# Residual loads of the edge-aggregation stage: their own semaphores and their own pipeline step on the sync engine

A Trainium2 kernel in raw Bass, reviewed for correctness before it was run.

## The reference

~~~python
import numpy as np
import jax
import jax.numpy as jnp
def _softmax(x, axis=-1):
    return jax.nn.softmax(x, axis=axis)
def _gelu(x):
    return jax.nn.gelu(x, approximate=True)
def _silu(x):
    return jax.nn.silu(x)
def _sigmoid(x):
    return jax.nn.sigmoid(x)
def _layernorm(x, axis=-1, eps=1e-05):
    m = jnp.mean(x, axis=axis, keepdims=True)
    v = jnp.var(x, axis=axis, keepdims=True)
    return (x - m) / jnp.sqrt(v + eps)
def _scatter_add(tgt, idx, src, axis=0):
    return tgt.at[idx].add(src)
def _segment_sum(src, seg, n):
    return jax.ops.segment_sum(src, seg, n)
kernel_name = 'mk_gnn_preln_d4_gnn_r64_3e697e'
def setup_inputs(seed: int=0):
    np.random.seed(seed)
    _w = jnp.asarray
    def _rec_inputs():
        import jax
        import jax.numpy as jnp
        _gk = jax.random.key(seed)
        x = -0.0001006 + 1 * jax.random.normal(jax.random.fold_in(_gk, 1), (50000, 96), jnp.float32)
        src = jax.random.randint(jax.random.fold_in(_gk, 2), (25000,), 0, 50000, jnp.int32)
        dst = jax.random.randint(jax.random.fold_in(_gk, 3), (25000,), 0, 50000, jnp.int32)
        _o = jnp.argsort(dst, stable=True)
        src = src[_o]
        dst = dst[_o]
        edge_attr_64 = 0.000189758 + 1.00013 * jax.random.normal(jax.random.fold_in(_gk, 12), (25000, 64), jnp.float32)
        edge_weight = jax.random.uniform(jax.random.fold_in(_gk, 14), (25000,), jnp.float32, 0.0, 0.999998)
        return (x, src, dst, edge_attr_64, edge_weight)
    x, src, dst, edge_attr_64, edge_weight = _rec_inputs()
    def _L0_gnn_setup():
        import jax, jax.numpy as jnp
        import numpy as np
        N_NODES = 50000
        N_EDGES = 12500
        D = 96
        def _gcn_conv(x, src, dst, ew, W, b):
            n = x.shape[0]
            loop = jnp.arange(n)
            src_a = jnp.concatenate([src, loop])
            dst_a = jnp.concatenate([dst, loop])
            w_a = jnp.concatenate([ew, jnp.ones((n,), ew.dtype)])
            deg = jax.ops.segment_sum(w_a, dst_a, num_segments=n)
            dis = jnp.where(deg > 0, jax.lax.rsqrt(deg), jnp.zeros_like(deg))
            norm = dis[src_a] * w_a * dis[dst_a]
            h = x @ W
            msg = h[src_a] * norm[:, None]
            out = jax.ops.segment_sum(msg, dst_a, num_segments=n)
            return out + b
        key = jax.random.key(seed)
        ks = jax.random.split(key, 10)
        x = jax.random.normal(ks[0], (N_NODES, D), dtype=jnp.float32)
        edge_index = jax.random.randint(ks[1], (2, N_EDGES), 0, N_NODES, dtype=jnp.int64)
        edge_weight = jax.random.uniform(ks[2], (N_EDGES,), dtype=jnp.float32)
        s = 1.0 / np.sqrt(D)
        W1 = jax.random.uniform(ks[3], (D, D), jnp.float32, -s, s)
        b1 = jnp.zeros((D,), jnp.float32)
        W2 = jax.random.uniform(ks[4], (D, D), jnp.float32, -s, s)
        b2 = jnp.zeros((D,), jnp.float32)
        W3 = jax.random.uniform(ks[5], (D, D), jnp.float32, -s, s)
        b3 = jnp.zeros((D,), jnp.float32)
        return {'x': x, 'edge_index': edge_index, 'edge_weight': edge_weight, 'W1': W1, 'b1': b1, 'W2': W2, 'b2': b2, 'W3': W3, 'b3': b3}
    _L0_gnn_all = _L0_gnn_setup()
    _L0_gnn_in = {k: v for k, v in _L0_gnn_all.items() if k in ('W1', 'b1', 'W2', 'b2', 'W3', 'b3')}
    del _L0_gnn_all
    def _L1_gnn_setup():
        import jax, jax.numpy as jnp
        import numpy as np
        N_NODES = 50000
        N_EDGES = 12500
        DIM = 96
        HEADS = 4
        LAYERS = 3
        NEG_SLOPE = 0.2
        def _gat_layer(x, src, dst, W, a_src, a_dst, b):
            N = x.shape[0]
            H, C = a_src.shape
            h = (x @ W).reshape(N, H, C)
            alpha_s = jnp.einsum('nhc,hc->nh', h, a_src)
            alpha_d = jnp.einsum('nhc,hc->nh', h, a_dst)
            e = jax.nn.leaky_relu(alpha_s[src] + alpha_d[dst], NEG_SLOPE)
            m = jax.ops.segment_max(e, dst, num_segments=N)
            m = jnp.where(jnp.isfinite(m), m, 0.0)
            ex = jnp.exp(e - m[dst])
            den = jax.ops.segment_sum(ex, dst, num_segments=N)
            alpha = ex / (den[dst] + 1e-16)
            msg = h[src] * alpha[:, :, None]
            out = jax.ops.segment_sum(msg, dst, num_segments=N)
            return out.reshape(N, H * C) + b
        key = jax.random.key(seed)
        ks = jax.random.split(key, 6)
        C = DIM // HEADS
        x = jax.random.normal(ks[0], (N_NODES, DIM), dtype=jnp.float32)
        edge_index = jax.random.randint(ks[1], (2, N_EDGES), 0, N_NODES, dtype=jnp.int32)
        W = jax.random.normal(ks[2], (LAYERS, DIM, DIM), dtype=jnp.float32) * (1.0 / np.sqrt(DIM))
        att_src = jax.random.normal(ks[3], (LAYERS, HEADS, C), dtype=jnp.float32) * (1.0 / np.sqrt(C))
        att_dst = jax.random.normal(ks[4], (LAYERS, HEADS, C), dtype=jnp.float32) * (1.0 / np.sqrt(C))
        bias = jnp.zeros((LAYERS, DIM), dtype=jnp.float32)
        return {'x': x, 'edge_index': edge_index, 'W': W, 'att_src': att_src, 'att_dst': att_dst, 'bias': bias}
    _L1_gnn_all = _L1_gnn_setup()
    _L1_gnn_in = {k: v for k, v in _L1_gnn_all.items() if k in ('W', 'att_src', 'att_dst', 'bias')}
    del _L1_gnn_all
    def _L2_gnn_setup():
        import jax, jax.numpy as jnp
        import numpy as np
        N_NODES = 50000
        N_EDGES = 12500
        D_MODEL = 96
        HEADS = 4
        key = jax.random.key(seed)
        ks = jax.random.split(key, 6)
        scale = 1.0 / np.sqrt(D_MODEL)
        return {'embeds': jax.random.normal(ks[0], (N_NODES, D_MODEL), dtype=jnp.float32), 'qW': jax.random.normal(ks[1], (D_MODEL, D_MODEL), dtype=jnp.float32) * scale, 'kW': jax.random.normal(ks[2], (D_MODEL, D_MODEL), dtype=jnp.float32) * scale, 'vW': jax.random.normal(ks[3], (D_MODEL, D_MODEL), dtype=jnp.float32) * scale, 'rows': jax.random.randint(ks[4], (N_EDGES,), 0, N_NODES, dtype=jnp.int32), 'cols': jax.random.randint(ks[5], (N_EDGES,), 0, N_NODES, dtype=jnp.int32)}
    _L2_gnn_all = _L2_gnn_setup()
    _L2_gnn_in = {k: v for k, v in _L2_gnn_all.items() if k in ('qW', 'kW', 'vW')}
    del _L2_gnn_all
    def _L3_gnn_setup():
        import jax, jax.numpy as jnp
        import numpy as np
        N, E = (50000, 12500)
        NODE_DIM, EDGE_DIM = (96, 64)
        IN_DIM = 2 * NODE_DIM + EDGE_DIM
        key = jax.random.key(seed)
        k = jax.random.split(key, 7)
        h = jax.random.normal(k[0], (N, NODE_DIM), dtype=jnp.float32)
        edge_index = jax.random.randint(k[1], (2, E), 0, N, dtype=jnp.int64)
        edge_attr = jax.random.normal(k[2], (E, EDGE_DIM), dtype=jnp.float32)
        s = 1.0 / np.sqrt(IN_DIM)
        W_e = jax.random.uniform(k[3], (IN_DIM, NODE_DIM), jnp.float32, -s, s)
        b_e = jax.random.uniform(k[4], (NODE_DIM,), jnp.float32, -s, s)
        W_n = jax.random.uniform(k[5], (IN_DIM, NODE_DIM), jnp.float32, -s, s)
        b_n = jax.random.uniform(k[6], (NODE_DIM,), jnp.float32, -s, s)
        return {'h': h, 'edge_index': edge_index, 'edge_attr': edge_attr, 'W_e': W_e, 'b_e': b_e, 'W_n': W_n, 'b_n': b_n}
    _L3_gnn_all = _L3_gnn_setup()
    _L3_gnn_in = {k: v for k, v in _L3_gnn_all.items() if k in ('W_e', 'b_e', 'W_n', 'b_n')}
    del _L3_gnn_all
    return {'x': x, 'src': src, 'dst': dst, 'edge_attr_64': edge_attr_64, 'edge_weight': edge_weight, 'L0_gnn_W1': _L0_gnn_in['W1'], 'L0_gnn_b1': _L0_gnn_in['b1'], 'L0_gnn_W2': _L0_gnn_in['W2'], 'L0_gnn_b2': _L0_gnn_in['b2'], 'L0_gnn_W3': _L0_gnn_in['W3'], 'L0_gnn_b3': _L0_gnn_in['b3'], 'L1_gnn_W': _L1_gnn_in['W'], 'L1_gnn_att_src': _L1_gnn_in['att_src'], 'L1_gnn_att_dst': _L1_gnn_in['att_dst'], 'L1_gnn_bias': _L1_gnn_in['bias'], 'L2_gnn_qW': _L2_gnn_in['qW'], 'L2_gnn_kW': _L2_gnn_in['kW'], 'L2_gnn_vW': _L2_gnn_in['vW'], 'L3_gnn_W_e': _L3_gnn_in['W_e'], 'L3_gnn_b_e': _L3_gnn_in['b_e'], 'L3_gnn_W_n': _L3_gnn_in['W_n'], 'L3_gnn_b_n': _L3_gnn_in['b_n']}
def reference(x, src, dst, edge_attr_64, edge_weight, L0_gnn_W1, L0_gnn_b1, L0_gnn_W2, L0_gnn_b2, L0_gnn_W3, L0_gnn_b3, L1_gnn_W, L1_gnn_att_src, L1_gnn_att_dst, L1_gnn_bias, L2_gnn_qW, L2_gnn_kW, L2_gnn_vW, L3_gnn_W_e, L3_gnn_b_e, L3_gnn_W_n, L3_gnn_b_n):
    import jax
    import jax.numpy as jnp
    def _L0_gnn_ref(x, edge_index, edge_weight, W1, b1, W2, b2, W3, b3):
        import jax, jax.numpy as jnp
        import numpy as np
        N_NODES = 50000
        N_EDGES = 12500
        D = 96
        def _gcn_conv(x, src, dst, ew, W, b):
            n = x.shape[0]
            loop = jnp.arange(n)
            src_a = jnp.concatenate([src, loop])
            dst_a = jnp.concatenate([dst, loop])
            w_a = jnp.concatenate([ew, jnp.ones((n,), ew.dtype)])
            deg = jax.ops.segment_sum(w_a, dst_a, num_segments=n)
            dis = jnp.where(deg > 0, jax.lax.rsqrt(deg), jnp.zeros_like(deg))
            norm = dis[src_a] * w_a * dis[dst_a]
            h = x @ W
            msg = h[src_a] * norm[:, None]
            out = jax.ops.segment_sum(msg, dst_a, num_segments=n)
            return out + b
        src, dst = (edge_index[0], edge_index[1])
        h = _gcn_conv(x, src, dst, edge_weight, W1, b1)
        h = jax.nn.relu(h)
        h = _gcn_conv(h, src, dst, edge_weight, W2, b2)
        h = jax.nn.relu(h)
        h = _gcn_conv(h, src, dst, edge_weight, W3, b3)
        return h
    def _L1_gnn_ref(x, edge_index, W, att_src, att_dst, bias):
        import jax, jax.numpy as jnp
        import numpy as np
        N_NODES = 50000
        N_EDGES = 12500
        DIM = 96
        HEADS = 4
        LAYERS = 3
        NEG_SLOPE = 0.2
        def _gat_layer(x, src, dst, W, a_src, a_dst, b):
            N = x.shape[0]
            H, C = a_src.shape
            h = (x @ W).reshape(N, H, C)
            alpha_s = jnp.einsum('nhc,hc->nh', h, a_src)
            alpha_d = jnp.einsum('nhc,hc->nh', h, a_dst)
            e = jax.nn.leaky_relu(alpha_s[src] + alpha_d[dst], NEG_SLOPE)
            m = jax.ops.segment_max(e, dst, num_segments=N)
            m = jnp.where(jnp.isfinite(m), m, 0.0)
            ex = jnp.exp(e - m[dst])
            den = jax.ops.segment_sum(ex, dst, num_segments=N)
            alpha = ex / (den[dst] + 1e-16)
            msg = h[src] * alpha[:, :, None]
            out = jax.ops.segment_sum(msg, dst, num_segments=N)
            return out.reshape(N, H * C) + b
        src = edge_index[0]
        dst = edge_index[1]
        for l in range(W.shape[0]):
            x = jax.nn.relu(_gat_layer(x, src, dst, W[l], att_src[l], att_dst[l], bias[l]))
        return x
    def _L2_gnn_ref(embeds, qW, kW, vW, rows, cols):
        import jax, jax.numpy as jnp
        import numpy as np
        N_NODES = 50000
        N_EDGES = 12500
        D_MODEL = 96
        HEADS = 4
        nvar, d = embeds.shape
        dh = d // HEADS
        e = rows.shape[0]
        q = (embeds[rows] @ qW).reshape(e, HEADS, dh)
        k = (embeds[cols] @ kW).reshape(e, HEADS, dh)
        v = (embeds[cols] @ vW).reshape(e, HEADS, dh)
        scores = jnp.clip(jnp.einsum('ehd,ehd->eh', q, k), -10.0, 10.0)
        exp_s = jnp.exp(scores)
        norms = jax.ops.segment_sum(exp_s, rows, num_segments=nvar)[rows]
        w = exp_s / (norms + 1e-08)
        res = jax.ops.segment_sum(w[:, :, None] * v, rows, num_segments=nvar).reshape(nvar, d)
        return embeds + res
    def _L3_gnn_ref(h, edge_index, edge_attr, W_e, b_e, W_n, b_n):
        import jax, jax.numpy as jnp
        import numpy as np
        N, E = (50000, 12500)
        NODE_DIM, EDGE_DIM = (96, 64)
        IN_DIM = 2 * NODE_DIM + EDGE_DIM
        src, dst = (edge_index[0], edge_index[1])
        concat = jnp.concatenate([h[src], h[dst], edge_attr], axis=-1)
        gates = jax.nn.sigmoid(concat @ W_e + b_e)
        messages = jax.nn.softplus(concat @ W_n + b_n)
        gated = gates * messages
        n = h.shape[0]
        h_new = jax.ops.segment_sum(gated, dst, num_segments=n)
        edge_count = jax.ops.segment_sum(jnp.ones((dst.shape[0],), h.dtype), dst, num_segments=n)
        edge_count = jnp.clip(edge_count, 1.0, None)[:, None]
        return h + h_new / edge_count
    edge_index = jnp.stack([src, dst])
    h = jnp.maximum(_layernorm(x, axis=-1), 0.0)
    x = x + _L0_gnn_ref(h, edge_index, edge_weight, L0_gnn_W1, L0_gnn_b1, L0_gnn_W2, L0_gnn_b2, L0_gnn_W3, L0_gnn_b3)
    h = jnp.maximum(_layernorm(x, axis=-1), 0.0)
    x = x + _L1_gnn_ref(h, edge_index, L1_gnn_W, L1_gnn_att_src, L1_gnn_att_dst, L1_gnn_bias)
    h = jnp.maximum(_layernorm(x, axis=-1), 0.0)
    x = x + _L2_gnn_ref(h, L2_gnn_qW, L2_gnn_kW, L2_gnn_vW, src, dst)
    h = jnp.maximum(_layernorm(x, axis=-1), 0.0)
    x = x + _L3_gnn_ref(h, edge_index, edge_attr_64, L3_gnn_W_e, L3_gnn_b_e, L3_gnn_W_n, L3_gnn_b_n)
    return x
_drawn_inputs = setup_inputs
def setup_inputs(seed=0):
    import zlib
    import numpy as np
    out = dict(_drawn_inputs(seed))
    spreads = {'L0_gnn_b1': (0.0, 0.498),
     'L0_gnn_b2': (0.0, 0.1),
     'L0_gnn_b3': (0.0, 0.1),
     'L1_gnn_bias': (0.0, 0.1)}
    factors = {'edge_weight': 4.466,
     'L1_gnn_att_src': 24.042,
     'L1_gnn_att_dst': 64.0,
     'L3_gnn_W_e': 2.684,
     'L3_gnn_b_e': 39.457,
     'L3_gnn_b_n': 23.18}
    for name, (base, spread) in spreads.items():
        noise = np.random.default_rng([zlib.crc32(name.encode()), seed]).standard_normal(out[name].shape)
        drawn = base * np.exp(spread * noise) if base else spread * noise
        out[name] = jnp.asarray(drawn.astype(out[name].dtype))
    for name, factor in factors.items():
        out[name] = (out[name] * factor).astype(out[name].dtype)
    return out
~~~

## The kernel before

This version deadlocked:

~~~text
DeadlockException: Deadlock detected!
simulate(): machine quiescent with 13 timeline(s) still parked — deadlock:
  core 0 I-14860: parked on SemWait { wait: SyncWait { sync_type: semaphore, id: 227, ant_name: Some("a_gcn3_pz"), wait_mode: sem_ge_reg, wait_value: None, wait_reg: Some("Pool_tmp_4748") }, receive_overhead_ns: 8 }
  core 0 I-14863: parked on SemWait { wait: SyncWait { sync_type: semaphore, id: 220, ant_name: Some("a_gcn3_ld0"), wait_mode: sem_ge_reg, wait_value: None, wait_reg: Some("DVE_tmp_4954") }, receive_overhead_ns: 11 }
  core 0 I-14890: parked on SemWait { wait: SyncWait { sync_type: semaphore, id: 225, ant_name: Some("a_gcn3_s"), wait_mode: sem_ge_reg, wait_value: None, wait_reg: Some("Activation_tmp_5891") }, receive_overhead_ns: 4 }
  core 0 I-4620: parked on SemWait { wait: SyncWait { sync_type: semaphore, id: 232, ant_name: Some("a_gcn3_ev"), wait_mode: sem_ge_reg, wait_value: None, wait_reg: Some("SP_tmp_4617") }, receive_overhead_ns: 0 }
  core 0 I-5473: parked on DeviceAcquire { device: Engine { engine: PE, component: WAIT_STAGE }, role: OTHER, parts: DeviceParts { mask: 65535, mode: 0 } }
  core 0 I-5473: parked on SemWait { wait: SyncWait { sync_type: semaphore, id: 228, ant_name: Some("a_gcn3_ct"), wait_mode: sem_ge_reg, wait_value: None, wait_reg: Some("PE_tmp_5470") }, receive_overhead_ns: 29 }
  core 0 I-5474: parked on DeviceAcquire { device: Engine { engine: PE, component: WAIT_STAGE }, role: OTHER, parts: DeviceParts { mask: 65535, mode: 0 } }
[cut]
~~~

Parts that the change does not touch are left out, as marked.

~~~python
import concourse.bass as bass
from concourse import mybir
from contextlib import ExitStack
ALU = mybir.AluOpType
ACT = mybir.ActivationFunctionType
AX = mybir.AxisListType
F32 = mybir.dt.float32
I32 = mybir.dt.int32
P = 128
N, D, E, DE = 50000, 96, 25000, 64
HEADS = 4
HC = D // HEADS
C = 7
CR = C * P
ET = 28 * C
EP = ET * P
ECH = ET // C
NCH = 56
NP = NCH * CR
ROWS = EP + NP
J = EP // P
ZROWS = EP + 2 * CR
GW = D + 2 * HEADS
BIG = 1.0e30
SKIP = 65536.0
EPS = 1.0e-5
M_DST, M_PREV, M_NORM, M_SELF, M_REP, M_N = 0, 1, 2, 3, 4, 5
I_SRCROW, I_SRCROW2, I_SRC, I_DST, I_OUT, I_N = 0, 1, 2, 3, 4, 5
POOL_DMA = {}
COUNTED = {}
class Stage:
    def __init__(self, nc, name, plain, credited, credit_of=None):
        self.nc, self.stack = nc, ExitStack()
        self.name = name
        self.s = {n: POOL_DMA[n] if n in POOL_DMA else self.stack.enter_context(nc.semaphore(f"{name}_{n}"))
# ... lines 36 to 50 left out
    def sb(self, name, shape, dt=F32):
        return self.stack.enter_context(self.nc.sbuf_tensor(f"{self.name}_{name}", shape, dt))
    def close(self, **pool):
        for n, added in pool.items():
            COUNTED[n] += added
        self.stack.close()
def chunk_rows(table, n, base=0):
    return table[bass.ds(n * CR + base, CR), :].rearrange("(p c) d -> p c d", c=C)
def chunk_tiles(table, n):
    return table[bass.ds(n * CR, CR), :].rearrange("(c p) d -> p c d", p=P)
def over(ap, shape):
    return ap.to_broadcast(shape)
def build(nc, t, out):
    top = ExitStack()
    with top:
        def dram(name, shape, dt=F32):
            return nc.dram_tensor(name, shape, dt).ap()
        def sb(name, shape, dt=F32):
            return top.enter_context(nc.sbuf_tensor(name, shape, dt))
        for n in ("g0", "g1", "sc0", "sc1", "add0", "add1"):
            POOL_DMA[n] = top.enter_context(nc.semaphore(n))
# ... lines 72 to 75 left out
        META = sb("META", [P, M_N, ET])
        IDX = sb("IDX", [P, I_N, ET], I32)
        FL = {n: sb(f"fl_{n}", [P, J]) for n in ("same_prev", "same_next", "tail", "first", "last",
                                                "pen_prev", "pen_first")}
        RT = {n: sb(f"rt_{n}", [HEADS, P]) for n in ("whole_prev", "whole_next", "pen_whole")}
        ps = top.enter_context(nc.psum_tensor("ps", [P, 4096], F32))
# ... lines 82 to 92 left out
        g = dict(nc=nc, t=t, d=d, out=out, ident=ident, last_row=last_row, eps_col=eps_col,
                 META=META, IDX=IDX, FL=FL, RT=RT, ps=ps)
# ... lines 95 to 114 left out
class Work:
    def __init__(self, st, per=1, pool=None):
        self.st, self.per, self.pool = st, per, pool or {}
        self.before, self.steps, self.after = {}, {}, {}
    def on(self, engine, *steps, before=None, after=None):
        self.steps[engine] = steps
        self.before[engine], self.after[engine] = before, after
def run(g, *works):
    nc = g["nc"]
    pairs = ECH // 2
    def program(engine, eng):
        mine = [w for w in works if engine in w.steps]
        if not mine:
            return
        lags = max([lag for w in mine for _, lag in w.steps[engine]], default=0)
        def turns(i, edge=True):
            for k in (0, 1):
                for w in mine:
# ... lines 133 to 171 left out
class Scans:
# ... lines 173 to 178 left out
    def begin(self, v):
        v.memset(self.edge[:], 0.0)
        v.drain()
    def cross(self, v, y, col, flags, op0, op1, first, back):
        nc, g, st, H = self.nc, self.g, self.st, self.heads
        v.drain()
        v.tensor_copy(self.edge[:, 0:H], y[:, col, :]).then_inc(st["to_pe"], 1)
        v.wait_ge(st["from_pe"], 2 * self.n + 1)
        v.tensor_copy(self.edge_t[:], g["ps"][0:HEADS, 0:P])
        v.memset(self.carry_t[:], first)
        v.drain()
        if back:
            v.tensor_tensor_scan(self.carry_t[:, 0:P][:, ::-1], g["RT"][flags][:, ::-1],
                                 self.edge_t[:, ::-1], first, op0, op1).then_inc(st["to_pe"], 1)
        else:
            v.tensor_tensor_scan(self.carry_t[:, 1:P + 1], g["RT"][flags][:],
                                 self.edge_t[:], first, op0, op1).then_inc(st["to_pe"], 1)
        v.wait_ge(st["from_pe"], 2 * self.n + 2)
        v.tensor_copy(self.carry[:], g["ps"][:, 512:512 + HEADS])
        v.drain()
        self.n += 1
    def total(self, v, y, x):
        F = self.g["FL"]
# ... lines 202 to 208 left out
    def maximum(self, v, y, x):
        F = self.g["FL"]
# ... lines 211 to 217 left out
    def spread(self, v, y, x, tmp):
        F = self.g["FL"]
# ... lines 220 to 229 left out
def pe_part(nc, st, g, sc, backs, pe):
    for n, back in enumerate(backs):
        pe.wait_ge(st["to_pe"], 2 * n + 1)
        nc.tensor.transpose(g["ps"][0:HEADS, 0:P], sc.edge[:], g["ident"][:]).then_inc(st["from_pe"], 1)
        pe.wait_ge(st["to_pe"], 2 * n + 2)
        c = sc.carry_t[:, 1:P + 1] if back else sc.carry_t[:, 0:P]
        nc.tensor.transpose(g["ps"][:, 512:512 + HEADS], c, g["ident"][0:HEADS, 0:HEADS]).then_inc(st["from_pe"], 1)
def prepare(nc, t, d, g):
# ... lines 238 to 242 left out
    X, Y, Z, T = (st.sb(x, [P, J, 1]) for x in ("X", "Y", "Z", "T"))
    whole = st.sb("whole", [P, 3, HEADS])
    L = st.sb("L", [P, 6, J])
# ... lines 246 to 249 left out
    with nc.Block() as block:
        @block.sync
        def _(sp):
# ... lines 253 to 258 left out
            with sp.Fori(0, NCH + 1) as i:
                sp.dma_start(d["res"][bass.ds(i * CR, CR), :].rearrange("(p c) d -> p (c d)", c=C),
                             zero[:]).then_inc(st["out"], 16)
            sp.wait_ge(st["out"], 16 * (NCH + 1))
            sp.wait_ge(st["sq"], 3)
# ... lines 264 to 270 left out
        def _(po):
# ... lines 272 to 274 left out
            po.affine_select(out=ident[:], in_=ident[:], compare_op=ALU.not_equal, fill=1.0,
                             base=0, pattern=[[-1, P]], channel_multiplier=1).then_inc(st["k"], 1)
            po.affine_select(out=g["last_row"][:], in_=g["last_row"][:], compare_op=ALU.not_equal, fill=1.0,
                             base=1 - P, pattern=[[1, 1]], channel_multiplier=1).then_inc(st["k"], 1)
            po.memset(zero[:], 0.0).then_inc(st["k"], 1)
        @block.tensor
        def _(pe):
# ... lines 282 to 339 left out
def find_sources(g):
# ... lines 341 to 351 left out
    S = st.sb("S", [P, 2, C, 3 * P])
    acc = st.sb("acc", [P, 2, 2, C])
    POS = st.sb("POS", [P, 2, ET])
    TR = st.sb("TR", [half, 3, 2, P])
    TL = st.sb("TL", [P, 3, ET])
# ... lines 357 to 360 left out
    META, IDX, ps = g["META"], g["IDX"], g["ps"]
    def load(sp):
        sp.dma_start(src[:], t["src_tiles"]).then_inc(st["ld"], 16)
        sp.dma_start(firsti[:], over(t["first"].unsqueeze(0), [P, ET])).then_inc(st["ld"], 16)
        sp.dma_start(ew[:], t["ew_tiles"]).then_inc(st["ld"], 16)
        sp.dma_start(dsti[:], t["dst_tiles"]).then_inc(st["ld"], 16)
# ... lines 367 to 400 left out
    def fine(v, n, k, i):
        v.drain()
        v.wait_ge(got[k], base[f"g{k}"] + 16 * C * (i + 1))
        for s in (0, 1):
            for c_ in range(C):
# ... lines 406 to 476 left out
def rows(g, kind):
# ... lines 478 to 483 left out
    G = len(groups_of(width))
# ... lines 485 to 491 left out
    XH = st.sb("XH", [P, 2, C, 2 * D])
    H, A = XH[:, :, :, 0:D], XH[:, :, :, D:2 * D]
# ... lines 494 to 498 left out
    HT = st.sb("HT", [D + 1, 2, CR])
    O = st.sb("O", [P, 2, C, ow])
    W = st.sb("W", [D + 1, width])
    extra = weights(g, st, W, kind)
    K = D + 1 if bias else D
# ... lines 504 to 508 left out
    X = X2 if kind in ("qy", "qkv_edges", "out") else A
# ... lines 510 to 513 left out
    lag_out = (2 if norm else 1) if product else 1
    def load(sp, n, k, i):
        if kind == "h1":
            sp.wait_ge(sh[k], 16 * i)
            sp.sem_inc(st["tick"], 1)
        if kind == "x1":
            sp.wait_ge(st["ev"], G * n + 2 - G)
        elif kind in ("qy", "qkv_edges", "out"):
            sp.wait_ge(st["y"], n + 1)
        elif norm:
            sp.wait_ge(st["h"], n + 1)
        else:
            sp.wait_ge(st["tr"], 2 * n)
        sp.dma_start(A[:, k], chunk_rows(first, n, 0 if kind == "h1" else row)).then_inc(ld[k], 16)
        if second is not None:
            to2 = R2[:, k] if kind == "out" else R2[:, k, :, 0:D]
# ... lines 530 to 539 left out
    def stats(v, n, k, i):
        v.drain()
        v.wait_ge(ld[k], 16 * nld * (i + 1))
        v.wait_ge(st["y" if kind in ("qy", "qkv_edges", "out") else "h"], n + 1)
        if kind == "qy":
# ... lines 545 to 585 left out
    def turn(pe, n, k, i):
        if norm:
            pe.wait_ge(st["h"], n + 3)
        else:
            pe.wait_ge(ld[k], 16 * nld * (i + 1))
        rows_ = H if norm else A
        for h, tiles in enumerate(((0, 1, 2, 3), (4, 5, 6))):
# ... lines 593 to 596 left out
    def multiply(pe, n, k, i):
        for q, tiles in enumerate(groups_of(width)):
            pe.wait_ge(st["ht"], 2 * n + (tiles[-1] >= 4) + 3)
            pe.wait_ge(st["ev"], G * n + q + 1)
            bank = 3072 + 512 * ((G * k + q) % 2)
            for m, c in enumerate(tiles):
                last = nc.tensor.matmul(ps[:, bank + m * width:bank + (m + 1) * width],
                                        HT[0:K, k, c * P:(c + 1) * P], W[0:K, :], start=True, stop=True)
            last.then_inc(st["mm"], 1)
    def from_psum(eng, n, k, i):
        eng.wait_ge(sto[k], 16 * nst * i)
        for q, tiles in enumerate(groups_of(width)):
            eng.wait_ge(st["mm"], G * n + q + 1 + 2 * G)
            bank = 3072 + 512 * ((G * k + q) % 2)
            z = ps[:, bank:bank + len(tiles) * width].rearrange("p (c w) -> p c w", w=width)
            cs = slice(tiles[0], tiles[-1] + 1)
            if kind == "x1":
                eng.tensor_tensor(O[:, k, cs, :], z, R2[:, k, cs, 0:D], ALU.add).then_inc(st["ev"], 1)
            elif kind == "qkv_edges":
                eng.activation(O[:, k, cs, 0:D], z[:, :, 0:D], ACT.Copy)
                eng.activation(O[:, k, cs, 2 * D:4 * D], z[:, :, D:3 * D], ACT.Copy).then_inc(st["ev"], 1)
            else:
                eng.activation(O[:, k, cs, 0:width], z, ACT.Relu if kind in ("h1", "h2") else ACT.Copy)\
                   .then_inc(st["ev"], 1)
    def store(act, n, k, i):
        if product:
            act.wait_ge(st["ev"], G * n + G + 2)
        if kind in ("qy", "qkv_edges", "out"):
            act.wait_ge(st["y"], n + 3)
# ... lines 626 to 653 left out
def weights(g, st, W, kind):
    t = g["t"]
    layer = {"h1": 1, "h2": 2, "x1": 3, "gcn1": 1, "gcn2": 2, "gcn3": 3}.get(kind)
    gat = {"gt": 0, "gt_edges": 0, "gat0": 1, "gat1": 2}.get(kind)
    att = st.sb("att", [D, 2, D])
    tmp = st.sb("tmp", [D, 2, D])
    loads = [0]
    def sync(sp, brow=None):
        if layer:
            sp.dma_start(W[0:D, :], t[f"gcn_w{layer}"]).then_inc(st["w"], 16)
            sp.dma_start(W[D:D + 1, :], t[f"gcn_b{layer}"].unsqueeze(0)).then_inc(st["w"], 16)
        elif gat is not None:
            sp.dma_start(W[0:D, 0:D], t["gat_w"][gat, :, :]).then_inc(st["w"], 16)
            for s, name in enumerate(("gat_src", "gat_dst")):
                sp.dma_start(att[:, s, :], over(t[name][gat].rearrange("h c -> (h c)").unsqueeze(0), [D, D]))\
                    .then_inc(st["w"], 16)
        elif kind == "qy":
            sp.dma_start(W[0:D, :], t["q_w"]).then_inc(st["w"], 16)
            sp.dma_start(brow[:], over(t["gat_b"][2:3, :], [P, D])).then_inc(st["w"], 16)
        elif kind == "qkv_edges":
            for s, name in enumerate(("q_w", "k_w", "v_w")):
                sp.dma_start(W[0:D, s * D:(s + 1) * D], t[name]).then_inc(st["w"], 16)
    n = 32 if layer or kind == "qy" else 48 if gat is not None or kind == "qkv_edges" else 0
    def vector(v):
        if gat is None:
            return
        v.wait_ge(st["w"], n)
        for s in (0, 1):
            v.tensor_tensor(tmp[:, s, :], W[0:D, 0:D], att[:, s, :], ALU.mult)
        v.drain()
        for s in (0, 1):
            last = v.reduce_sum(W[0:D, D + s * HEADS:D + (s + 1) * HEADS],
                                tmp[:, s, :].rearrange("p (h e) -> p h e", h=HEADS), AX.X)
        last.then_inc(st["wx"], 1)
    def tensor(pe):
        if n:
            pe.wait_ge(st["w"], n)
        if gat is not None:
            pe.wait_ge(st["wx"], 1)
    return dict(sync=sync, vector=vector, tensor=tensor, loads=n)
def aggregate(g, kind):
    nc, t, d = g["nc"], g["t"], g["d"]
    gcn, gat, edge = kind.startswith("gcn"), kind.startswith("gat"), kind == "edge"
    first, add, last_gat = kind == "gcn1", kind == "gcn3", kind == "gat2"
    wz = D + 1 if edge else D
    wo = wz if edge or gcn or last_gat else GW
    gw = 2 * D if first else GW if gat else wz
    K = D + 1 if gcn or edge else D
    groups = groups_of(wo)
    G_ = len(groups)
    ngot = 2 * C if first else C
    st = Stage(nc, f"a_{kind}", ["tick", "one", "os", "ix", "w", "wx", "bc", "ld0", "ld1", "g0", "g1", "st0", "st1", "zero", "sc0", "sc1"],
               ["s", "dg", "pz", "ct", "zt", "rl", "mm", "ev"], dict(pz=2 * C, mm=2 * G_))
    pool = dict(g0=8 * ngot * ECH, g1=8 * ngot * ECH) if gcn else dict(sc0=8 * C * ECH, sc1=8 * C * ECH) if edge else {}
    w = Work(st, pool=pool)
    base = dict(COUNTED)
    G = st.sb("G", [P, 2, C, gw])
    OWN = st.sb("OWN", [P, 2, C, gw]) if gcn else None
    DG = st.sb("DG", [P, 2, C, P]) if gcn else None
    MSG = st.sb("MSG", [P, 2, C, D]) if gat else None
    al = st.sb("al", [P, 2, C, HEADS])
    DR = st.sb("DR", [P, 2, C, P], I32)
    S = st.sb("S", [P, 2, C, P])
    XM = st.sb("XM", [P, 2, C, P])
    ZT = st.sb("ZT", [D + 1, 2, CR])
    RL = st.sb("RL", [D, 2, CR]) if gat else None
    W = st.sb("W", [D + 1, wo])
    bcol = st.sb("bcol", [D, 1])
    X0 = st.sb("X0", [P, 2, C, D])
    O = st.sb("O", [P, 2, C, D if edge else wo])
    rc = st.sb("rc", [P, C])
    mc = st.sb("mc", [P, 2, M_N, C])
    ic = st.sb("ic", [P, 2, 2, C], I32)
    ld, got, sto = [st["ld0"], st["ld1"]], [st["g0"], st["g1"]], [st["st0"], st["st1"]]
    sca = [st["sc0"], st["sc1"]]
    ps, ident = g["ps"], g["ident"]
    table = {"gcn1": d["hx"], "gcn2": d["h1"], "gcn3": d["h2"]}.get(kind)
    to = {"gcn1": d["h1"], "gcn2": d["h2"], "gcn3": d["x1"], "gat0": d["gt2"], "gat1": d["gt2"], "gat2": d["zr"]}.get(kind)
    nld = 1 + (2 if gat or edge or add else 0 if first else 1)
    nst = 2 if first else 1
    identity = edge or last_gat
    extra = weights(g, st, W, kind)
    def begin_sp(sp):
        extra["sync"](sp)
        if gat:
            sp.dma_start(bcol[:], t["gat_b"][int(kind[-1]), :].unsqueeze(1)).then_inc(st["bc"], 16)
    def load(sp, n, k, i):
        sp.wait_ge(st["s"], n + 1)
        sp.dma_start(DR[:, k], over(t["dst_lin"][bass.ds(n * CR, CR)].rearrange("(c p) -> c p", p=P).unsqueeze(0), [P, C, P]))\
            .then_inc(ld[k], 16)
        if gat:
            sp.dma_start(G[:, k], chunk_tiles(d["gr"], n)).then_inc(ld[k], 16)
            sp.dma_start(al[:, k], chunk_tiles(d["alpha"], n)).then_inc(ld[k], 16)
        elif edge:
            sp.wait_ge(st["pz"], C * n + C)
            sp.sem_inc(st["tick"], 1)
            sp.wait_ge(st["ev"], G_ * n + 2 - G_)
            sp.dma_start(G[:, k], chunk_tiles(d["msg3"], n)).then_inc(ld[k], 16)
            sp.dma_start(X0[:, k], chunk_tiles(d["base"], n)).then_inc(ld[k], 16)
        elif not first:
            sp.wait_ge(st["pz"], C * n + C)
            sp.dma_start(OWN[:, k], chunk_tiles(table[0:EP, :], n)).then_inc(ld[k], 16)
            if add:
                sp.wait_ge(st["ev"], G_ * n + 2 - G_)
                sp.dma_start(X0[:, k], chunk_tiles(d["x0d"], n)).then_inc(ld[k], 16)
    def fetch(po, n, k, i):
        po.wait_ge(st["pz"], C * n + C)
        if first:
            po.wait_ge(sto[k], 16 * nst * i)
        po.tensor_copy(ic[:, k, 0, :], g["IDX"][:, I_SRC if first else I_SRCROW, bass.ds(n * C, C)])
        po.tensor_copy(ic[:, k, 1, :], g["IDX"][:, I_DST, bass.ds(n * C, C)]).then_inc(st["ix"], 1)
        po.wait_ge(st["ix"], n + 1)
        po.sem_inc(st["tick"], 1)
        for c in range(C):
            po.indirect_dma_start(out=G[:, k, c, :], out_offset=None, in_=table,
                                  in_offset=bass.IndirectOffsetOnAxis(ap=ic[:, k, 0, c:c + 1], axis=0),
                                  bounds_check=table.shape[0] - 1, oob_is_err=False).then_inc(got[k], 16)
            if first:
                po.indirect_dma_start(out=OWN[:, k, c, :], out_offset=None, in_=table,
                                      in_offset=bass.IndirectOffsetOnAxis(ap=ic[:, k, 1, c:c + 1], axis=0),
                                      bounds_check=NP - 1, oob_is_err=False).then_inc(got[k], 16)
    def begin_v(v):
        v.memset(ZT[:], 1.0)
        v.drain()
        if edge or last_gat:
            v.tensor_copy(W[0:wo, :], ident[0:wo, 0:wo]).then_inc(st["zero"], 1)
        else:
            v.memset(rc[:], 0.0).then_inc(st["zero"], 1)
        extra["vector"](v)
    def build_s(v, n, k, i):
        v.wait_ge(ld[k], 16 * nld * (i + 1))
        v.wait_ge(st["pz"], C * n + C)
        v.wait_ge(st["zt"], n + 1)
        v.wait_ge(st["dg"], n + 1) if gcn else None
        v.tensor_copy(mc[:, k], g["META"][:, :, bass.ds(n * C, C)])
        v.drain()
        if gat:
            v.tensor_tensor(MSG[:, k].rearrange("p c (h e) -> p c h e", h=HEADS),
                            G[:, k, :, 0:D].rearrange("p c (h e) -> p c h e", h=HEADS),
# ... lines 793 to 807 left out
    def sums(pe, n, k, i):
        pe.wait_ge(st["s"], n + 3)
        if gcn:
            pe.wait_ge(st["dg"], n + 3)
            pe.wait_ge(got[k], base[f"g{k}"] + 16 * ngot * (i + 1))
        pe.wait_ge(ld[k], 16 * nld * (i + 1))
        for c in range(C):
            z = ps[0:wz, ((k * C + c) % 2) * 512:((k * C + c) % 2) * 512 + P]
            pe.wait_ge(st["ct"], C * n + c + 1)
            rows_ = MSG[:, k, c, :] if gat else G[:, k, c, 0:wz]
            last = nc.tensor.matmul(z, rows_, S[:, k, c, :], start=True, stop=not gcn)
            if gcn:
                last = nc.tensor.matmul(z, OWN[:, k, c, 0:D], DG[:, k, c, :], start=False, stop=True)
            last.then_inc(st["pz"], 1)
    def carry(v, n, k, i):
        v.wait_ge(st["mm"], G_ * n + G_)
        for c in range(C):
            before = ZT[0:wz, k, c * P - 1:c * P] if c else ZT[0:wz, 1 - k, CR - 1:CR]
            z = ps[0:wz, ((k * C + c) % 2) * 512:((k * C + c) % 2) * 512 + P]
            v.wait_ge(st["pz"], C * n + c + 1 + 2 * C)
            v.wait_ge(st["ct"], C * n + c + 2)
            v.scalar_tensor_tensor(out=ZT[0:wz, k, c * P:(c + 1) * P], in0=XM[0:wz, k, c, :], scalar=before, in1=z,
                                   op0=ALU.mult, op1=ALU.add).then_inc(st["ct"], 1)
        v.wait_ge(st["ct"], C * n + C + 2)
        v.sem_inc(st["zt"], 1)
    def activate(act, n, k, i):
        act.wait_ge(st["zt"], n + 3)
        act.wait_ge(st["mm"], G_ * n + G_)
        act.activation(RL[:, k, :], ZT[0:D, k, :], ACT.Relu, bias=bcol[:]).then_inc(st["rl"], 1)
    def multiply(pe, n, k, i):
        if gat:
            pe.wait_ge(st["rl"], n + 3)
        else:
            pe.wait_ge(st["zt"], n + 3)
        for q, tiles in enumerate(groups):
            pe.wait_ge(st["ev"], G_ * n + q + 1)
            bank = 1024 + 512 * ((G_ * k + q) % 2)
            for m, c in enumerate(tiles):
                lhs = (RL if gat else ZT)[0:K, k, c * P:(c + 1) * P]
                last = nc.tensor.matmul(ps[:, bank + m * wo:bank + (m + 1) * wo], lhs, W[0:K, :], start=True, stop=True)
            last.then_inc(st["mm"], 1)
    def from_psum(eng, n, k, i):
        if edge:
            eng.wait_ge(sca[k], base[f"sc{k}"] + 16 * C * i)
        else:
            eng.wait_ge(sto[k], 16 * nst * i)
        for q, tiles in enumerate(groups):
            eng.wait_ge(st["mm"], G_ * n + q + 1 + 2 * G_)
            bank = 1024 + 512 * ((G_ * k + q) % 2)
            z = ps[:, bank:bank + len(tiles) * wo].rearrange("p (c w) -> p c w", w=wo)
            cs = slice(tiles[0], tiles[-1] + 1)
            if add:
                eng.tensor_tensor(O[:, k, cs, :], z, X0[:, k, cs, :], ALU.add).then_inc(st["ev"], 1)
            elif edge:
                eng.tensor_scalar(rc[:, cs], z[:, :, D], 1.0, None, ALU.max)
                eng.drain()
                eng.reciprocal(rc[:, cs], rc[:, cs])
                eng.drain()
                eng.tensor_tensor(O[:, k, cs, :], z[:, :, 0:D], over(rc[:, cs].unsqueeze(2), [P, len(tiles), D]), ALU.mult)
                eng.drain()
                eng.tensor_tensor(O[:, k, cs, :], O[:, k, cs, :], X0[:, k, cs, :], ALU.add).then_inc(st["ev"], 1)
            else:
                eng.activation(O[:, k, cs, :], z, ACT.Relu if gcn else ACT.Copy).then_inc(st["ev"], 1)
    def store(act, n, k, i):
        act.wait_ge(st["ev"], G_ * n + G_ + 2)
        act.dma_start(chunk_tiles(to[0:EP, :], n), O[:, k]).then_inc(sto[k], 16)
        if first:
            act.dma_start(chunk_tiles(d["x0d"], n), OWN[:, k, :, D:2 * D]).then_inc(sto[k], 16)
    def end(act):
        for k in (0, 1):
            act.wait_ge(sto[k], 16 * nst * (ECH // 2))
    def scatter(po, n, k, i):
        po.wait_ge(sca[k], base[f"sc{k}"] + 16 * C * i)
        po.tensor_copy(ic[:, k, 0, :], g["IDX"][:, I_OUT, bass.ds(n * C, C)]).then_inc(st["ix"], 1)
        po.wait_ge(st["ix"], n + 1)
        po.wait_ge(st["ev"], G_ * n + G_ + 2)
        po.sem_inc(st["tick"], 1)
        for c in range(C):
            po.indirect_dma_start(out=g["out"], in_=O[:, k, c, :], in_offset=None,
                                  out_offset=bass.IndirectOffsetOnAxis(ap=ic[:, k, 0, c:c + 1], axis=0),
                                  bounds_check=NP - 1, oob_is_err=False).then_inc(sca[k], 16)
    def end_scatter(po):
        for k in (0, 1):
            po.wait_ge(sca[k], base[f"sc{k}"] + 16 * C * (ECH // 2))
    def begin_pe(pe):
        pe.wait_ge(st["zero"], 1)
        extra["tensor"](pe)
    def begin_act(act):
        if gat:
            act.wait_ge(st["bc"], 16)
        if kind == "gat0" or kind == "gat1":
            act.wait_ge(st["zero"], 1)
            act.activation(RL[:, 0, 0:P], ZT[0:D, 0, 0:P], ACT.Relu, bias=bcol[:], scale=0.0).then_inc(st["one"], 1)
            act.wait_ge(st["one"], 2)
            act.activation(O[:, 0, 0, :], ps[:, 1024:1024 + wo], ACT.Copy).then_inc(st["one"], 1)
            act.wait_ge(st["one"], 3)
            act.dma_start(d["gt2"][EP:EP + P, :], O[:, 0, 0, :]).then_inc(st["os"], 16)
            act.wait_ge(st["os"], 16)
    def begin_pe2(pe):
        begin_pe(pe)
        if kind == "gat0" or kind == "gat1":
            pe.wait_ge(st["one"], 1)
            nc.tensor.matmul(ps[:, 1024:1024 + wo], RL[0:D, 0, 0:P], W[0:D, :], start=True, stop=True).then_inc(st["one"], 1)
            pe.wait_ge(st["one"], 3)
    w.on("sync", (load, 0), before=begin_sp)
    by_vector = add or edge
    w.on("vector", (build_s, 0), (carry, 1), *([(from_psum, 2)] if by_vector else []), before=begin_v)
    act = [(build_dg, 0)] if gcn else []
    act += [(activate, 1)] if gat else []
    act += [] if by_vector else [(from_psum, 2)]
    act += [] if edge else [(store, 2)]
    if act:
        w.on("scalar", *act, before=begin_act, after=None if edge else end)
    w.on("tensor", (sums, 1), (multiply, 2), before=begin_pe2)
    if gcn:
        w.on("gpsimd", (fetch, 0))
    if edge:
        w.on("gpsimd", (scatter, 2), after=end_scatter)
    return w
def gat_gather(g, layer):
    nc, d = g["nc"], g["d"]
    st = Stage(nc, f"gg{layer}", ["tick", "ix", "g0", "g1", "st0", "st1"], [])
    w = Work(st, pool=dict(g0=8 * C * ECH, g1=8 * C * ECH))
    G = st.sb("G", [P, 2, C, GW])
    ic = st.sb("ic", [P, 2, C], I32)
    got, sto = [st["g0"], st["g1"]], [st["st0"], st["st1"]]
    base = dict(COUNTED)
    table, column = (d["gt2"], I_SRCROW2) if layer else (d["gt"], I_SRCROW)
    def fetch(po, n, k, i):
        po.wait_ge(sto[k], 32 * i)
        po.tensor_copy(ic[:, k, :], g["IDX"][:, column, bass.ds(n * C, C)]).then_inc(st["ix"], 1)
        po.wait_ge(st["ix"], n + 1)
        po.sem_inc(st["tick"], 1)
        for c in range(C):
            po.indirect_dma_start(out=G[:, k, c, :], out_offset=None, in_=table,
                                  in_offset=bass.IndirectOffsetOnAxis(ap=ic[:, k, c:c + 1], axis=0),
                                  bounds_check=table.shape[0] - 1, oob_is_err=False).then_inc(got[k], 16)
    def store(sp, n, k, i):
        sp.wait_ge(got[k], base[f"g{k}"] + 16 * C * (i + 1))
        sp.dma_start(chunk_tiles(d["gr"], n), G[:, k]).then_inc(sto[k], 16)
        sp.dma_start(chunk_tiles(d["asrc"], n), G[:, k, :, D:D + HEADS]).then_inc(sto[k], 16)
    def end(sp):
        for k in (0, 1):
            sp.wait_ge(sto[k], 32 * (ECH // 2))
    w.on("gpsimd", (fetch, 0))
    w.on("sync", (store, 0), after=end)
    return w
def gat_softmax(nc, layer, t, d, g):
    st = Stage(nc, f"gs{layer}", ["tick", "ld", "to_pe", "from_pe", "e", "st"], [])
    AS, AD, B, T, M = (st.sb(x, [P, J, HEADS]) for x in ("AS", "AD", "B", "T", "M"))
    sc = Scans(nc, st, g, HEADS)
    with nc.Block() as block:
        @block.sync
        def _(sp):
            sp.dma_start(AS[:], d["asrc"].rearrange("(q j) h -> q j h", j=J)).then_inc(st["ld"], 16)
# ... lines 963 to 994 left out
def patch_last_rows(nc, t, d, g):
# ... lines 996 to 999 left out
    R = st.sb("R", [half, 2, 3 * D])
    ykv_tiles = d["ykv"].rearrange("(k p) w -> k p w", p=P)
    with nc.Block() as block:
        @block.sync
        def _(sp):
            sp.dma_start(tf[:], d["lin"][5, :].rearrange("(a k p) -> k a p", a=2, p=P)).then_inc(st["ld"], 16)
            sp.wait_ge(st["g0"], COUNTED["g0"] + 32)
            for a in (0, 1):
                sp.dma_start(ykv_tiles[a * half:(a + 1) * half, P - 1, :], R[:, a, :]).then_inc(st["st"], 16)
# ... lines 1009 to 1014 left out
        def _(po):
            po.wait_ge(st["c"], 1)
            for a in (0, 1):
                po.indirect_dma_start(out=R[:, a, :], out_offset=None, in_=d["ykv"],
                                      in_offset=bass.IndirectOffsetOnAxis(ap=tii[:, a:a + 1], axis=0),
                                      bounds_check=EP - 1, oob_is_err=False).then_inc(st["g0"], 16)
    st.close(g0=32)
def attention(g):
# ... lines 1023 to 1027 left out
    G = st.sb("G", [P, 2, C, 2 * D])
    K = st.sb("K", [P, 2, C, 3 * D])
    KD = st.sb("KD", [P, 2, C, 3 * D])
    DR = st.sb("DR", [P, 2, CR], I32)
    S = st.sb("S", [P, 2, C, P])
    PR = st.sb("PR", [P, C, D])
    ss = st.sb("ss", [P, 2, C, HEADS])
    MS = st.sb("MS", [P, 2, C, D + HEADS])
# ... lines 1036 to 1039 left out
    ps = g["ps"]
    def load(sp, n, k, i):
        sp.wait_ge(st["kv"], C * n + C)
        sp.dma_start(DR[:, k], over(t["dst_lin"][bass.ds(n * CR, CR)].unsqueeze(0), [P, CR])).then_inc(ld[k], 16)
        sp.dma_start(K[:, k], chunk_tiles(d["ykv"], n)).then_inc(ld[k], 16)
    def store_ys(sp, n, k, i):
        sp.wait_ge(got[k], base[f"g{k}"] + 16 * C * (i + 1))
        sp.dma_start(chunk_tiles(d["ys"], n), G[:, k, :, D:2 * D]).then_inc(sy[k], 16)
    def end_ys(sp):
        for k in (0, 1):
            sp.wait_ge(sy[k], 16 * (ECH // 2))
    def fetch(po, n, k, i):
        po.wait_ge(sy[k], 16 * i)
        po.sem_inc(st["tick"], 1)
        po.wait_ge(st["sc"], n + 1)
        po.tensor_copy(ic[:, k, :], g["IDX"][:, I_SRCROW, bass.ds(n * C, C)]).then_inc(st["ix"], 1)
        po.wait_ge(st["ix"], n + 1)
        po.sem_inc(st["tick"], 1)
        for c in range(C):
# ... lines 1059 to 1061 left out
    def spread(pe, n, k, i):
        pe.wait_ge(st["s"], n + 3)
        pe.wait_ge(ld[k], 32 * (i + 1))
        for c in range(C):
            pe.wait_ge(st["ev"], C * n + c + 1)
            nc.tensor.matmul(ps[:, c * 512:c * 512 + 3 * D], S[:, k, c, :], K[:, k, c, :],
                             start=True, stop=True).then_inc(st["kv"], 1)
# ... lines 1069 to 1071 left out
    def to_sbuf(act, n, k, i):
        act.wait_ge(st["ms"], n + 1)
        act.wait_ge(sto[k], 32 * i)
        for c in range(C):
            act.wait_ge(st["kv"], C * n + c + 1 + 2 * C)
            act.activation(KD[:, k, c, :], ps[:, c * 512:c * 512 + 3 * D], ACT.Copy).then_inc(st["ev"], 1)
    def store(act, n, k, i):
        act.wait_ge(st["ms"], n + 3)
        act.dma_start(chunk_tiles(d["msg"], n), MS[:, k]).then_inc(sto[k], 16)
        act.dma_start(chunk_tiles(d["yd"], n), KD[:, k, :, 0:D]).then_inc(sto[k], 16)
    def end(act):
        for k in (0, 1):
            act.wait_ge(sto[k], 32 * (ECH // 2))
    def scores(v, n, k, i):
        v.wait_ge(st["ev"], C * n + C + C)
        v.wait_ge(got[k], base[f"g{k}"] + 16 * C * (i + 1))
        v.wait_ge(sto[k], 32 * i)
        v.tensor_tensor(PR[:], G[:, k, :, 0:D], KD[:, k, :, D:2 * D], ALU.mult)
# ... lines 1090 to 1114 left out
def accumulate(nc, t, d, g):
    st = Stage(nc, "acc", ["tick", "ld0", "ld1", "k", "dump", "add0", "add1"], ["s", "mm", "ev"])
    MS = st.sb("MS", [P, 2, C, D + HEADS])
    SR = st.sb("SR", [P, 2, CR], I32)
    S = st.sb("S", [P, 2, C, CR])
    LOW = st.sb("LOW", [P, C, CR])
# ... lines 1121 to 1124 left out
    SF = st.sb("SF", [P, ET])
    ic = st.sb("ic", [P, 2, C], I32)
    O = st.sb("O", [P, 2, C, D + HEADS])
    ld, add = [st["ld0"], st["ld1"]], [st["add0"], st["add1"]]
    ps = g["ps"]
    WM = D + HEADS
    def at(b):
        return (b // 4) * 512 + (b % 4) * P
    with nc.Block() as block:
        @block.sync
        def _(sp):
            sp.dma_start(dump[:], t["dump_row"]).then_inc(st["dump"], 16)
            with sp.Fori(0, ECH // 2) as i:
                for k in (0, 1):
                    n = 2 * i + k
                    sp.wait_ge(st["mm"], n + 1)
                    sp.dma_start(SR[:, k], over(t["src_lin"][bass.ds(n * CR, CR)].unsqueeze(0), [P, CR])).then_inc(ld[k], 16)
                    sp.dma_start(MS[:, k], chunk_tiles(d["msg"], n)).then_inc(ld[k], 16)
        @block.gpsimd
        def _(po):
# ... lines 1145 to 1148 left out
            with po.Fori(0, ECH // 2) as i:
                for k in (0, 1):
                    n = 2 * i + k
                    po.wait_ge(st["ev"], n + 3)
                    po.sem_inc(st["tick"], 1)
                    for c in range(C):
# ... lines 1155 to 1162 left out
        def _(pe):
            with pe.Fori(0, ECH // 2) as i:
                for k in (0, 1):
                    n = 2 * i + k
                    pe.wait_ge(st["s"], n + 3)
                    pe.wait_ge(ld[k], 32 * (i + 1))
                    pe.wait_ge(st["ev"], n + 2)
                    for b in range(C):
                        for a in range(C):
# ... lines 1172 to 1175 left out
        def _(v):
# ... lines 1177 to 1180 left out
            with v.Fori(0, ECH // 2) as i:
                for k in (0, 1):
# ... lines 1183 to 1205 left out
                    v.tensor_copy(O[:, k, 4:C, :],
                                  ps[:, 512:512 + 3 * P].rearrange("p (c w) -> p c w", w=P)[:, :, 0:WM]).then_inc(st["ev"], 1)
    st.close(add0=8 * C * ECH, add1=8 * C * ECH)
def layer_norm(nc, v, st, X, H, SQ, small, n, av):
# ... lines 1210 to 1227 left out
def gates(nc, t, d, g):
    st = Stage(nc, "gate", ["tick", "ix", "w", "ld0", "ld1", "g0", "g1", "st0", "st1"],
               ["x", "var", "root", "h", "tr", "ht", "mm", "ab", "ms"])
    Y = st.sb("Y", [P, 2, 2 * C, D])
    RG = st.sb("RG", [P, 2, 2 * C, D + HEADS])
    EA = st.sb("EA", [DE, 2, CR])
    H = st.sb("H", [P, 2 * C, D])
    SQ = st.sb("SQ", [P, 2 * C, D])
    small = st.sb("small", [P, 3, 2 * C])
    rb = st.sb("rb", [P, 2 * C, HEADS])
    B = st.sb("B", [P, 2, C, D])
    HT = st.sb("HT", [D + 1, C, 2 * P])
    W = st.sb("W", [D + 1, 3, 2 * D])
    AB, TT, LG = (st.sb(x, [P, C, 2 * D]) for x in ("AB", "TT", "LG"))
    MS = st.sb("MS", [P, 2, C, D + 1])
    GE = st.sb("GE", [P, C, D])
# ... lines 1244 to 1247 left out
    with nc.Block() as block:
        @block.sync
        def _(sp):
# ... lines 1251 to 1256 left out
            with sp.Fori(0, ECH // 2) as i:
                for k in (0, 1):
                    n = 2 * i + k
                    sp.wait_ge(st["mm"], n + 1)
                    sp.dma_start(Y[:, k, 0:C, :], chunk_tiles(d["ys"], n)).then_inc(ld[k], 16)
                    sp.dma_start(Y[:, k, C:2 * C, :], chunk_tiles(d["yd"], n)).then_inc(ld[k], 16)
                    sp.dma_start(EA[:, k, :], t["ea_t"][:, bass.ds(n * CR, CR)]).then_inc(ld[k], 16)
        @block.gpsimd
        def _(po):
            with po.Fori(0, ECH // 2) as i:
                for k in (0, 1):
                    n = 2 * i + k
                    po.wait_ge(st["h"], n + 1)
                    po.tensor_copy(ic[:, k, 0, :], g["IDX"][:, I_SRC, bass.ds(n * C, C)])
                    po.tensor_copy(ic[:, k, 1, :], g["IDX"][:, I_DST, bass.ds(n * C, C)]).then_inc(st["ix"], 1)
                    po.wait_ge(st["ix"], n + 1)
                    po.sem_inc(st["tick"], 1)
                    for s in (0, 1):
# ... lines 1275 to 1344 left out
        def _(act):
            with act.Fori(0, ECH // 2) as i:
                for k in (0, 1):
# ... lines 1348 to 1356 left out
                    act.wait_ge(st["ms"], n + 3)
                    act.dma_start(chunk_tiles(d["msg3"], n), MS[:, k]).then_inc(sto[k], 16)
                    act.dma_start(chunk_tiles(d["base"], n), B[:, k]).then_inc(sto[k], 16)
            for k in (0, 1):
                act.wait_ge(sto[k], 32 * (ECH // 2))
    st.close(g0=2 * 8 * C * ECH, g1=2 * 8 * C * ECH)
def kernel(**inputs):
# ... lines 1364 to 1390 left out
    t = {k: nc.dram_tensor(f"in_{k}", v.shape, mybir.dt.from_np(v.dtype), kind="ExternalInput").ap()
         for k, v in arrays.items()}
    out = nc.dram_tensor("out_0", (NP, D), F32, kind="ExternalOutput").ap()
# ... lines 1394 to 1397 left out
~~~

## The change

The last GCN aggregation and the gated edge aggregation add a residual tile `X0` when they evacuate PSUM on the vector engine. The change moves the load of `X0` out of `load` into a step `load_x0` that trails by one chunk and counts on `lx0`/`lx1`. `build_s` and `sums` then no longer wait for `X0`, and `from_psum` waits for `X0` itself. This removes the cycle in which `build_s` of a chunk waited for a buffer that only a later step in the same vector turn could free.

~~~diff
--- before.py
+++ after.py
@@ -701,9 +701,9 @@
     K = D + 1 if gcn or edge else D
     groups = groups_of(wo)
     G_ = len(groups)
     ngot = 2 * C if first else C
-    st = Stage(nc, f"a_{kind}", ["tick", "one", "os", "ix", "w", "wx", "bc", "ld0", "ld1", "g0", "g1", "st0", "st1", "zero", "sc0", "sc1"],
+    st = Stage(nc, f"a_{kind}", ["tick", "one", "os", "ix", "w", "wx", "bc", "ld0", "ld1", "g0", "g1", "st0", "st1", "lx0", "lx1", "zero", "sc0", "sc1"],
                ["s", "dg", "pz", "ct", "zt", "rl", "mm", "ev"], dict(pz=2 * C, mm=2 * G_))
     pool = dict(g0=8 * ngot * ECH, g1=8 * ngot * ECH) if gcn else dict(sc0=8 * C * ECH, sc1=8 * C * ECH) if edge else {}
     w = Work(st, pool=pool)
     base = dict(COUNTED)
@@ -724,15 +724,15 @@
     rc = st.sb("rc", [P, C])
     mc = st.sb("mc", [P, 2, M_N, C])
     ic = st.sb("ic", [P, 2, 2, C], I32)
     ld, got, sto = [st["ld0"], st["ld1"]], [st["g0"], st["g1"]], [st["st0"], st["st1"]]
-    sca = [st["sc0"], st["sc1"]]
+    sca, lx = [st["sc0"], st["sc1"]], [st["lx0"], st["lx1"]]
     ps, ident = g["ps"], g["ident"]
     table = {"gcn1": d["hx"], "gcn2": d["h1"], "gcn3": d["h2"]}.get(kind)
     to = {"gcn1": d["h1"], "gcn2": d["h2"], "gcn3": d["x1"], "gat0": d["gt2"], "gat1": d["gt2"], "gat2": d["zr"]}.get(kind)
-    nld = 1 + (2 if gat or edge or add else 0 if first else 1)
+    nld = 3 if gat else 1 if first else 2
     nst = 2 if first else 1
-    identity = edge or last_gat
+    by_vector = add or edge
     extra = weights(g, st, W, kind)
     def begin_sp(sp):
         extra["sync"](sp)
         if gat:
@@ -745,18 +745,15 @@
             sp.dma_start(G[:, k], chunk_tiles(d["gr"], n)).then_inc(ld[k], 16)
             sp.dma_start(al[:, k], chunk_tiles(d["alpha"], n)).then_inc(ld[k], 16)
         elif edge:
             sp.wait_ge(st["pz"], C * n + C)
-            sp.sem_inc(st["tick"], 1)
-            sp.wait_ge(st["ev"], G_ * n + 2 - G_)
             sp.dma_start(G[:, k], chunk_tiles(d["msg3"], n)).then_inc(ld[k], 16)
-            sp.dma_start(X0[:, k], chunk_tiles(d["base"], n)).then_inc(ld[k], 16)
         elif not first:
             sp.wait_ge(st["pz"], C * n + C)
             sp.dma_start(OWN[:, k], chunk_tiles(table[0:EP, :], n)).then_inc(ld[k], 16)
-            if add:
-                sp.wait_ge(st["ev"], G_ * n + 2 - G_)
-                sp.dma_start(X0[:, k], chunk_tiles(d["x0d"], n)).then_inc(ld[k], 16)
+    def load_x0(sp, n, k, i):
+        sp.wait_ge(st["ev"], G_ * n + 2 - G_)
+        sp.dma_start(X0[:, k], chunk_tiles(d["base" if edge else "x0d"], n)).then_inc(lx[k], 16)
     def fetch(po, n, k, i):
         po.wait_ge(st["pz"], C * n + C)
         if first:
             po.wait_ge(sto[k], 16 * nst * i)
@@ -850,8 +847,10 @@
         if edge:
             eng.wait_ge(sca[k], base[f"sc{k}"] + 16 * C * i)
         else:
             eng.wait_ge(sto[k], 16 * nst * i)
+        if by_vector:
+            eng.wait_ge(lx[k], 16 * (i + 1))
         for q, tiles in enumerate(groups):
             eng.wait_ge(st["mm"], G_ * n + q + 1 + 2 * G_)
             bank = 1024 + 512 * ((G_ * k + q) % 2)
             z = ps[:, bank:bank + len(tiles) * wo].rearrange("p (c w) -> p c w", w=wo)
@@ -908,10 +907,9 @@
         if kind == "gat0" or kind == "gat1":
             pe.wait_ge(st["one"], 1)
             nc.tensor.matmul(ps[:, 1024:1024 + wo], RL[0:D, 0, 0:P], W[0:D, :], start=True, stop=True).then_inc(st["one"], 1)
             pe.wait_ge(st["one"], 3)
-    w.on("sync", (load, 0), before=begin_sp)
-    by_vector = add or edge
+    w.on("sync", (load, 0), *([(load_x0, 1)] if by_vector else []), before=begin_sp)
     w.on("vector", (build_s, 0), (carry, 1), *([(from_psum, 2)] if by_vector else []), before=begin_v)
     act = [(build_dg, 0)] if gcn else []
     act += [(activate, 1)] if gat else []
     act += [] if by_vector else [(from_psum, 2)]
~~~

## The check

The check is the build for the chip, then a run in the instruction-level simulator with its race detector on. The run must end, and the outputs must be finite and agree with the reference within bounds. The ways it can end:

A. it passes
B. a data race: two accesses to the same memory (SBUF, PSUM or DRAM) that nothing orders, a PSUM bank conflict among them
C. a semaphore race: a wait that different increments can meet, or an increment or clear that is not ordered with a wait and can change what the wait sees
D. deadlock or hang: instructions wait on each other for ever, whether the build finds the cycle, the simulator stops, or the run times out
E. NaN or inf turns up in an output or on the way
F. wrong values: finite, but they differ from the reference by more than the check allows
G. a read of memory that was never written or still holds another tile's data, or an access out of bounds
H. the build refuses the kernel: no space, an operand or instruction that the hardware rules do not allow, or a check of the builder such as low-precision accumulation
I. the chip stops the program with an error

## The review, before the run

**Old cycle.** On the vector engine, turn n runs `build_s(n)`, `carry(n-1)`, `from_psum(n-2)`. The old `load(n)` held `X0` behind `ev >= G_*n + 2 - G_`, which means `from_psum(n-2)`. `build_s(n)` waited for all three loads on `ld[k]`. At n = 2 neither side could move, which matches the dump: SP on `ev`, DVE on `ld0`.

**New order, turn n.** The sync engine runs `load(n)`, `load_x0(n-1)`.
- `load(n)` needs `build_s(n-2)` through `s` and `sums(n-2)` through `pz`. Both belong to earlier turns.
- `load_x0(n-1)` needs `from_psum(n-3)`, which is vector turn n-1.
- `from_psum(n-2)` needs `load_x0(n-2)` (sync turn n-1), `multiply(n-2)` and `store(n-4)`.
- On PE, `sums(n-1)` alternates with `carry(n-1)` through `ct` and `pz`. `multiply(n-2)` then alternates with `from_psum(n-2)` through `ev` and `mm`.

No step waits for a later turn, and the waits inside one turn are acyclic. A second work on the same engines adds no cycle if works keep one order everywhere, but `run` is mostly hidden.

**Counts.**
- `ld`: gcn3 loads `DR` and `OWN`, edge loads `DR` and `G`, so 2. gcn2 has 2, gcn1 has 1 and gat has 3. `nld = 3 if gat else 1 if first else 2` agrees.
- `lx[k]`: one DMA of 16 per chunk of that parity; `eng.wait_ge(lx[k], 16 * (i + 1))` agrees. The next load on that slot waits for the `from_psum` that already consumed the previous count, so two loads never share the semaphore in flight. That meets the one-semaphore-per-slot rule in the Trainium skill's "DMA: Bandwidth & Descriptors".
- `ev`: with credit 2 and `G_` = 2 (96 or 97 columns, four tiles per bank), `load_x0` waits for 0, 2, 4, 6. Chunk 2 needs 4 = 2 + `G_`, so chunk 0 is fully evacuated.
- Semaphore supply: the dump's ids put this stage at about 213 to 232. This stage takes two more.

**Buffers.**
- `X0[:, k]`: DMA writes, vector reads; `lx` orders the read and `ev` the rewrite.
- `OWN` and edge `G`: rewritten after `pz` reaches `C*n + C`, when `sums(n-2)` has read them.
- `DR`: rewritten after `s`.
- `O[:, k]`: guarded by `sto` or, for edge, `sca`.
- `ZT[:, k]`: `carry` waits for `mm`, so `multiply(n-2)` has read it.
- The removed `tick` stood between two adjacent waits in the edge load. Each wait there is now followed by its own DMA, as in gcn2.

**PSUM.** `sums` alternates banks 0 and 1 by `(k*C + c) % 2`; seven tiles per chunk keep the parity continuous. `ct >= C*n + c + 1` with credit 2 frees the bank used two matmuls earlier. `multiply` alternates banks 2 and 3 under `ev`. This keeps PE and the readers apart by bank, as "PSUM — Partial Sum Buffer" asks.

**Build and names.** `by_vector` is now defined before `from_psum` and the `w.on` calls use it. `identity` is dropped and no shown line reads it. Shapes and SBUF sizes are unchanged. The first `load_x0` waits for 0, as `sto` does at i = 0.

**Values.** The same `X0` rows are loaded with the same index n and added once. Edge still computes max(count, 1), a reciprocal, a product and a sum, with drains between dependent instructions.

**Least trust.** The earlier run stopped in gcn3, so that run gives no evidence for the three gat aggregations, attention, accumulate, gates or the edge scatter in this form. The scatter into `g["out"]` relies on hidden `I_OUT` values being unique and on hidden stage order against the row work that also fills `out`. The sync engine's first lagged step in this stage also relies on hidden prologue and epilogue code, although PE and DVE already use lags 1 and 2 there.

Chances: A 0.52, B 0.12, C 0.04, D 0.12, E 0.03, F 0.11, G 0.03, H 0.02, I 0.01.

Forecast: A.

## The result

The version passed the check.

## Why

**The cycle that was there.** In code order the vector turn for chunk n is `build_s(n)`, `carry(n-1)`, `from_psum(n-2)`. The waiter `build_s` comes first and the holder `from_psum` last, on one engine. In the old code the sync engine put the `X0` load on `ld[k]`, behind `sp.wait_ge(st["ev"], G_ * n + 2 - G_)`.

Two groups per chunk and a starting credit of 2 on `ev` are inferred from `multiply` and `from_psum`. With them the wait is 0, 2, 4 for chunks 0, 1, 2. Chunk 2 is the first that needs `from_psum(0)`, and that step stands behind `build_s(2)`. `build_s(2)` waited for all three loads of its slot.

The dump agrees. SP is parked on `a_gcn3_ev` and DVE on `a_gcn3_ld0`. The PE park on `ct` also fits: after `carry(0)` the count is 2 + 7 = 9, and the third matmul group of `sums(1)` needs 10.

**What opens it.** `X0` now counts on `lx[k]`, and only `from_psum` waits for it, with `eng.wait_ge(lx[k], 16 * (i + 1))`. `load(n)` needs `build_s(n-2)` and `sums(n-2)`, both from earlier turns. `load_x0(2)` needs `from_psum(0)`, which still stands behind `build_s(2)`, but `build_s(2)` no longer waits for that load.

Three small slips would have broken this; none was run.
- `nld` left at 3 would make `build_s` wait for 48 per trip where 32 arrive, a hang.
- The wait on `lx` placed in `build_s` would restore the old cycle.
- `load_x0` with lag 0 listed before `load` would restore it too: `load(2)` would stand behind the wait for `from_psum(0)`.

By the printed waits, lag 0 after `load` would also be free of a cycle. The separate semaphore and the place of the wait carry the fix; the lag adds slack.

**Reuse of `X0`.** The DMA writes `X0[:, k]` and the vector engine reads it. `load_x0(n+2)` waits for `ev >= 2n + 4`, which is the credit 2 plus both groups of chunks 0 to n. A threshold lower by one would let the DMA overwrite the second group's rows while they are read (not run). The same wait keeps two loads from being in flight on one `lx` semaphore.

**The other counts.** gcn3 puts `DR` and `OWN` on `ld`, edge puts `DR` and `G`, and `nld` is 2 for both. gcn1 stays at 1, gcn2 at 2 and gat at 3. From the dump, `ld0` is 220 and `ev` is 232; this stage takes two more semaphores.

**What the evidence does not settle.** The earlier version deadlocked and this one passed, and the diff touches only this area, so the two runs together credit the change as a whole. The split, the lag and the removal of the `tick` increment were not run apart. The code of `run` that places lagged steps is left out above, and so is the code that sets the credits. The edge stage held the same `ev` wait, but no run shows it deadlocking by itself.

## On a chip

No chip run is shown. "DMA: Bandwidth & Descriptors" in the Trainium skill says a transfer has landed only at the full count of 16, which the `lx` waits use, and that repeated destination rows in one indirect scatter keep only one writer's data. The edge scatter into `g["out"]` therefore rests on index values in lines left out above.

## The review in hindsight

The forecast was right. What decided it was writing each engine's turn in code order, seeing that "`build_s(n)` waited for all three loads on `ld[k]`", and then finding that under the new code "No step waits for a later turn". Matching the parked semaphores in the dump to that cycle tied the cause to a run.

The counts for `ld`, `lx` and `ev` hold when worked out again. The review did not separate what the lag does from what the new semaphore does. By the printed waits the lag is not what breaks the cycle. That leaves the verdict unchanged.

## What to carry to other kernels

When several loads share one completion count, the first step that waits for the full count waits for all of them, including loads it does not use. If one of those loads needs a buffer that only a step behind that waiter on its engine frees, the pipeline stops once the initial credits run out, as the earlier run did here. Give such a load its own semaphore for each buffer slot, put the wait at its consumer, and recompute every threshold that counted it. Then list each engine's steps in code order, and check that no wait, followed through the steps of the other engines, leads back to a step behind the waiter.
